# Placement of the next head's key masking in the Vector engine's per-head schedule of a fused attention, routed-expert and LayerNorm kernel

A Trainium2 kernel in raw Bass, reviewed for correctness before it was run.

## The reference

~~~python
import numpy as np
import jax
import jax.numpy as jnp
def _softmax(x, axis=-1):
    return jax.nn.softmax(x, axis=axis)
def _gelu(x):
    return jax.nn.gelu(x, approximate=True)
def _silu(x):
    return jax.nn.silu(x)
def _sigmoid(x):
    return jax.nn.sigmoid(x)
def _layernorm(x, axis=-1, eps=1e-05):
    m = jnp.mean(x, axis=axis, keepdims=True)
    v = jnp.var(x, axis=axis, keepdims=True)
    return (x - m) / jnp.sqrt(v + eps)
def _scatter_add(tgt, idx, src, axis=0):
    return tgt.at[idx].add(src)
def _segment_sum(src, seg, n):
    return jax.ops.segment_sum(src, seg, n)
kernel_name = 'mk_seq_postln_d1_jaxref_r8_cc7ee3'
def setup_inputs(seed: int=0):
    np.random.seed(seed)
    _w = jnp.asarray
    def _L0_attn_setup():
        import jax, jax.numpy as jnp
        import numpy as np
        EMBED_DIM = 128
        NUM_HEADS = 16
        HEAD_DIM = EMBED_DIM // NUM_HEADS
        WL_CHANNELS = 16
        BATCH = 1
        SEQ = 128
        KERR = 2.7e-18 * 1000000.0
        SCALE = 1.0 / np.sqrt(HEAD_DIM)
        W_INIT = 0.02
        key = jax.random.key(seed)
        ks = jax.random.split(key, 7)
        x = jax.random.normal(ks[0], (BATCH, SEQ, EMBED_DIM), dtype=jnp.float32)
        Wq = jax.random.normal(ks[1], (EMBED_DIM, EMBED_DIM), dtype=jnp.float32) * W_INIT
        Wk = jax.random.normal(ks[2], (EMBED_DIM, EMBED_DIM), dtype=jnp.float32) * W_INIT
        Wv = jax.random.normal(ks[3], (EMBED_DIM, EMBED_DIM), dtype=jnp.float32) * W_INIT
        Wo = jax.random.normal(ks[4], (EMBED_DIM, EMBED_DIM), dtype=jnp.float32) * W_INIT
        bq = jnp.zeros((EMBED_DIM,), jnp.float32)
        bk = jnp.zeros((EMBED_DIM,), jnp.float32)
        bv = jnp.zeros((EMBED_DIM,), jnp.float32)
        bo = jnp.zeros((EMBED_DIM,), jnp.float32)
        phase_modulators = jax.random.normal(ks[5], (WL_CHANNELS, NUM_HEADS), dtype=jnp.float32)
        interference_weights = jnp.ones((WL_CHANNELS,), jnp.float32)
        return {'x': x, 'Wq': Wq, 'bq': bq, 'Wk': Wk, 'bk': bk, 'Wv': Wv, 'bv': bv, 'Wo': Wo, 'bo': bo, 'phase_modulators': phase_modulators, 'interference_weights': interference_weights}
    _L0_attn_in = _L0_attn_setup()
    def _L0_ffn_setup():
        import jax, jax.numpy as jnp
        import numpy as np
        TOP_K = 2
        key = jax.random.key(seed)
        ks = jax.random.split(key, 5)
        B, T, D, F, E = (2, 256, 128, 512, 8)
        x = jax.random.normal(ks[0], (B, T, D), dtype=jnp.float32)
        router_w = jax.random.normal(ks[1], (D, E + 1), dtype=jnp.float32) * 0.02
        router_b = jax.random.normal(ks[2], (E + 1,), dtype=jnp.float32) * 0.02
        w1 = jax.random.normal(ks[3], (E, D, F), dtype=jnp.float32) * 0.02
        w2 = jax.random.normal(ks[4], (E, F, D), dtype=jnp.float32) * 0.02
        return {'x': x, 'router_w': router_w, 'router_b': router_b, 'w1': w1, 'w2': w2}
    _L0_ffn_in = _L0_ffn_setup()
    _d = {'L0_attn_x': _L0_attn_in['x'], 'L0_attn_Wq': _L0_attn_in['Wq'], 'L0_attn_bq': _L0_attn_in['bq'], 'L0_attn_Wk': _L0_attn_in['Wk'], 'L0_attn_bk': _L0_attn_in['bk'], 'L0_attn_Wv': _L0_attn_in['Wv'], 'L0_attn_bv': _L0_attn_in['bv'], 'L0_attn_Wo': _L0_attn_in['Wo'], 'L0_attn_bo': _L0_attn_in['bo'], 'L0_attn_phase_modulators': _L0_attn_in['phase_modulators'], 'L0_attn_interference_weights': _L0_attn_in['interference_weights'], 'L0_ffn_router_w': _L0_ffn_in['router_w'], 'L0_ffn_router_b': _L0_ffn_in['router_b'], 'L0_ffn_w1': _L0_ffn_in['w1'], 'L0_ffn_w2': _L0_ffn_in['w2']}
    _x0 = _d['L0_attn_x']
    _d['L0_attn_x'] = jax.random.normal(jax.random.fold_in(jax.random.key(seed), 1), (4, 1024, 128), dtype=_x0.dtype)
    del _x0
    return _d
def reference(L0_attn_x, L0_attn_Wq, L0_attn_bq, L0_attn_Wk, L0_attn_bk, L0_attn_Wv, L0_attn_bv, L0_attn_Wo, L0_attn_bo, L0_attn_phase_modulators, L0_attn_interference_weights, L0_ffn_router_w, L0_ffn_router_b, L0_ffn_w1, L0_ffn_w2):
    def _L0_attn_ref(x, Wq, bq, Wk, bk, Wv, bv, Wo, bo, phase_modulators, interference_weights):
        import jax, jax.numpy as jnp
        import numpy as np
        EMBED_DIM = 128
        NUM_HEADS = 16
        HEAD_DIM = EMBED_DIM // NUM_HEADS
        WL_CHANNELS = 16
        BATCH = 1
        SEQ = 128
        KERR = 2.7e-18 * 1000000.0
        SCALE = 1.0 / np.sqrt(HEAD_DIM)
        W_INIT = 0.02
        B, S, E = x.shape
        H, D = (NUM_HEADS, HEAD_DIM)
        def proj(W, b):
            y = jnp.einsum('bse,ef->bsf', x, W) + b
            return y.reshape(B, S, H, D).transpose(0, 2, 1, 3)
        Q = proj(Wq, bq)
        K = proj(Wk, bk)
        V = proj(Wv, bv)
        cos_pm = jnp.cos(phase_modulators)
        def wl_step(acc, wl):
            cpm, iw = wl
            m = cpm[None, :, None, None]
            Qw = Q * m
            Kw = K * m
            scores = jnp.einsum('bhqd,bhkd->bhqk', Qw, Kw) * SCALE
            scores = scores * jnp.cos(KERR * scores * scores)
            attn = jax.nn.softmax(scores, axis=-1)
            out = jnp.einsum('bhqk,bhkd->bhqd', attn, V)
            return (acc + out * iw, None)
        acc0 = jnp.zeros((B, H, S, D), x.dtype)
        acc, _ = jax.lax.scan(wl_step, acc0, (cos_pm, interference_weights))
        combined = acc / WL_CHANNELS
        combined = combined.transpose(0, 2, 1, 3).reshape(B, S, E)
        return jnp.einsum('bse,ef->bsf', combined, Wo) + bo
    def _L0_ffn_ref(x, router_w, router_b, w1, w2):
        import jax, jax.numpy as jnp
        import numpy as np
        TOP_K = 2
        E = w1.shape[0]
        logits = x @ router_w + router_b
        probs = jax.nn.softmax(logits, axis=-1)
        top_v, top_i = jax.lax.top_k(probs, TOP_K)
        gates = jnp.sum(jax.nn.one_hot(top_i, E + 1, dtype=x.dtype) * top_v[..., None], axis=-2)
        h = jax.nn.gelu(jnp.einsum('btd,edf->ebtf', x, w1), approximate=False)
        y = jnp.einsum('ebtf,efd->ebtd', h, w2)
        out = jnp.einsum('bte,ebtd->btd', gates[..., :E], y) + gates[..., E:] * x
        return out
    x = L0_attn_x
    x = _layernorm(x + _L0_attn_ref(x, L0_attn_Wq, L0_attn_bq, L0_attn_Wk, L0_attn_bk, L0_attn_Wv, L0_attn_bv, L0_attn_Wo, L0_attn_bo, L0_attn_phase_modulators, L0_attn_interference_weights), axis=-1)
    x = _layernorm(x + _L0_ffn_ref(x, L0_ffn_router_w, L0_ffn_router_b, L0_ffn_w1, L0_ffn_w2), axis=-1)
    return x
_drawn_inputs = setup_inputs
def setup_inputs(seed=0):
    import zlib
    import numpy as np
    out = dict(_drawn_inputs(seed))
    spreads = {'L0_attn_bq': (0.0, 0.8),
     'L0_attn_bk': (0.0, 0.8),
     'L0_attn_bv': (0.0, 0.375),
     'L0_attn_bo': (0.0, 0.1),
     'L0_attn_interference_weights': (1.0, 0.6)}
    factors = {'L0_attn_Wq': 8.0,
     'L0_attn_Wk': 8.0,
     'L0_attn_Wv': 8.0,
     'L0_attn_Wo': 2.925,
     'L0_attn_phase_modulators': 8.0,
     'L0_ffn_router_w': 6.429,
     'L0_ffn_router_b': 8.0,
     'L0_ffn_w1': 5.623,
     'L0_ffn_w2': 5.541}
    for name, (base, spread) in spreads.items():
        noise = np.random.default_rng([zlib.crc32(name.encode()), seed]).standard_normal(out[name].shape)
        drawn = base * np.exp(spread * noise) if base else spread * noise
        out[name] = jnp.asarray(drawn.astype(out[name].dtype))
    for name, factor in factors.items():
        out[name] = (out[name] * factor).astype(out[name].dtype)
    return out
~~~

## The kernel before

This version deadlocked:

~~~text
DeadlockException: Deadlock detected!
simulate(): machine quiescent with 40 timeline(s) still parked — deadlock:
  core 0 I-173: parked on SemWait { wait: SyncWait { sync_type: semaphore, id: 148, ant_name: Some("tile_hidden"), wait_mode: sem_ge_reg, wait_value: None, wait_reg: Some("SP_tmp_170") }, receive_overhead_ns: 0 }
  core 0 I-2871: parked on DeviceAcquire { device: Engine { engine: PE, component: WAIT_STAGE }, role: OTHER, parts: DeviceParts { mask: 65535, mode: 0 } }
  core 0 I-2871: parked on SemWait { wait: SyncWait { sync_type: semaphore, id: 132, ant_name: Some("pv_read"), wait_mode: sem_ge_reg, wait_value: None, wait_reg: Some("PE_tmp_2821") }, receive_overhead_ns: 29 }
  core 0 I-2872: parked on DeviceAcquire { device: Engine { engine: PE, component: WAIT_STAGE }, role: OTHER, parts: DeviceParts { mask: 65535, mode: 0 } }
  core 0 I-2873: parked on DeviceAcquire { device: Engine { engine: PE, component: WAIT_STAGE }, role: OTHER, parts: DeviceParts { mask: 65535, mode: 0 } }
  core 0 I-2874: parked on DeviceAcquire { device: Engine { engine: PE, component: WAIT_STAGE }, role: OTHER, parts: DeviceParts { mask: 65535, mode: 0 } }
  core 0 I-2875: parked on DeviceAcquire { device: Engine { engine: PE, component: WAIT_STAGE }, role: OTHER, parts: DeviceParts { mask: 65535, mode: 0 } }
  core 0 I-2876: parked on DeviceAcquire { device: Engine { engine: PE, component: WAIT_STAGE }, role: OTHER, parts: DeviceParts { mask: 65535, mode: 0 } }
[cut]
~~~

Parts that the change does not touch are left out, as marked.

~~~python
from contextlib import ExitStack
import numpy as np
import concourse.bass as bass
from concourse import mybir
FP32 = mybir.dt.float32
I32 = mybir.dt.int32
ALU = mybir.AluOpType
ACT = mybir.ActivationFunctionType
AX = mybir.AxisListType
P = 128
B, S, E = 4, 1024, 128
H, D, W = 16, 8, 16
NE, F, NR = 8, 512, 9
KT = S // P
HALF = 512
NH = B * H
VC = 32
G = 4
QG = S // G
NCH = 2 * W
CK = KT // 2
SLOTS = 4
GT = 4
NG = B * S // (GT * P)
FC = F // P
TAIL = KT // GT
PAIRS = NH // 2
FIRST_PAIR = H // 2
SCALE = 1.0 / np.sqrt(D)
KERR = 2.7e-18 * 1000000.0
EPS = 1e-5
SAFE_SCORE = 9000.0
SAFE_PRODUCT = SAFE_SCORE / (SCALE * D)
MAGIC = 1.5 * 2.0 ** 23
TWO_PI = (6.28125, 0.0019352436065673828, 6.357301884918343e-08)
PI = 3.1415925
RSQRT_SEED = float(0x5F3759DF)
# ... lines 38 to 40 left out
VSTEPS = 10
START = 1
SP_FULLS, SP_FREES = KT + 2, KT + 1
def build(nc, x, wq, bq, wk, bk, wv, bv, wo, bo, pm, iw, rw, rb, w1, w2, out):
    qt_dram = nc.dram_tensor("qt_scratch", (B, P, S), FP32, kind="Internal").ap()
    kt_dram = nc.dram_tensor("kt_scratch", (B, P, S), FP32, kind="Internal").ap()
    v_dram = nc.dram_tensor("v_scratch", (B, P, KT, E), FP32, kind="Internal").ap()
    att_dram = nc.dram_tensor("att_scratch", (B * S // P, P, E), FP32, kind="Internal").ap()
# ... lines 49 to 51 left out
    with ctx:
        def sb(name, shape, dt=FP32):
            return ctx.enter_context(nc.sbuf_tensor(name, shape, dt))
        def ps(name, shape):
            return ctx.enter_context(nc.psum_tensor(name, shape, FP32))
        def sem(name):
            return ctx.enter_context(nc.semaphore(name))
# ... lines 59 to 119 left out
        CONST_DMAS = 12
# ... lines 121 to 380 left out
        def scalar_main(act):
# ... lines 382 to 384 left out
            def quads(n, first, last):
                with act.Fori(first, last) as quad:
                    for i in range(8):
# ... lines 388 to 394 left out
                        apart(act)
                        cols = CK * S - (HALF if half == 1 and w2 == 1 else 0)
                        nc.scalar.activation(ring[:, i % SLOTS, 0:cols],
                                             scores[:, bass.ds(n % 2, 1), half * CK:(half + 1) * CK, :].rearrange("p o k s -> p (o k s)")[:, 0:cols],
# ... lines 399 to 412 left out
        def score_tile(pe, m, k, first=False, slot_read=None):
            if k == 0:
                pe.wait_ge(km_ready, m + 1)
                if not first:
                    pe.wait_ge(sc_free, SP_FREES * m)
            elif k == 1:
                if not first:
                    pe.wait_ge(diff_ready, KT * m)
            else:
                pe.wait_ge(sc_free, SP_FREES * m + k - 1)
            if slot_read is not None:
                pe.wait_ge(*slot_read)
            for half in range(2):
# ... lines 426 to 440 left out
        def weigh_values(pe, n, buf, pair, half):
            if pair == 0 and half == 0:
                pe.wait_ge(vh_ready, n + 1)
            pe.wait_ge(probs_ready, NCH * n + 4 * pair + 2 * half + 2 + START)
            for k in range(CK):
                for g in range(G):
                    qh, w2 = g // 2, g % 2
                    col = k * S + qh * HALF
                    probs = ring[:, 2 * half + w2, col:col + HALF]
                    if half == 1 and k == CK - 1 and g == G - 1:
                        pe.wait_ge(vexp_step, VSTEPS * (8 * n + pair + 1))
                        probs = vprobs[:, pair % 2, :]
                    last = nc.tensor.matmul(pv[g * VC:(g + 1) * VC, pair % 2, :], vh[:, buf, half * CK + k, :], probs,
                                            start=(half == 0 and k == 0), stop=(half == 1 and k == CK - 1))
            last.then_inc(slot_free, 2)
        def transpose_numer(pe, n, quad):
# ... lines 457 to 478 left out
                pe.wait_ge(tile_w1, 16 * (i + 1))
                pe.wait_ge(sc_free, SP_FREES * (m + 1))
                pe.wait_ge(diff_ready, KT * (m + 1))
            elif k >= 2:
                pe.wait_ge(tile_hidden_copied, 4 * i + k - 1)
            for j in range(2 * FC):
                col = (2 * FC * k + j) * P
                last = nc.tensor.matmul(sc[:, k % 2, j * P:(j + 1) * P], tile_w[:, col:col + P], tile_x1T[:, :], start=True, stop=True)
            last.then_inc(tile_hidden, 1)
        def tile_part_two(pe, i, nxt, wi):
            if wi == 0:
                pe.wait_ge(tile_w2, 16 * (i + 1))
                pe.wait_ge(tile_gelu, i + 1)
                pe.wait_ge(diff_ready, KT * (nxt + 1 if nxt is not None else NH))
            for e in (2 * wi, 2 * wi + 1):
                for c in range(FC):
                    col = (e * FC + c) * P
                    last = nc.tensor.matmul(sc[:, 1, e * P:(e + 1) * P], tile_h[:, col:col + P], tile_w[:, col:col + P],
                                            start=(c == 0), stop=(c == FC - 1))
            if wi == 3:
                last.then_inc(tile_products, 1)
        def head_products(pe, n, nxt, tile_no=None, part=0):
            buf = 1 if part == 2 else 0
            for quad in range(4):
                for wi in range(4):
                    if quad == 2 and wi == 0 and part == 1 and tile_no is not None:
                        tile_router(pe, tile_no)
                    if wi == 0 and quad:
                        pe.wait_ge(pv_read, 8 * n + 2 * quad - 1)
                    weigh_values(pe, n, buf, 2 * quad + wi // 2, wi % 2)
                    if wi == 0 and quad:
                        if quad == 2 and part == 1 and tile_no is not None:
                            pe.wait_ge(tile_logits_made, tile_no + 1)
                        transpose_numer(pe, n, quad - 1)
                    at = 4 * quad + wi
                    if nxt is not None:
                        if at == 0 and tile_no is not None:
                            score_tile(pe, nxt, 0, slot_read=(tile_hidden_copied, 4 * tile_no + 3) if part == 2 else None)
                            score_tile(pe, nxt, 1, slot_read=(tile_hidden_copied, 4 * tile_no + 4) if part == 2 else (tile_added, tile_no + START))
                        elif at < 4:
                            score_tile(pe, nxt, 2 * at)
                            score_tile(pe, nxt, 2 * at + 1)
                        elif at == 8:
                            transpose_colmax(pe, nxt)
                        elif at == 9:
                            broadcast_rowmax(pe, nxt)
                    if tile_no is not None and part == 1:
                        if quad == 1 and wi:
                            if wi == 1:
                                tile_attention(pe, tile_no, n)
                            elif wi == 2:
                                tile_projection(pe, tile_no)
                            else:
                                tile_transpose(pe, tile_no)
                        elif 11 <= at < 15:
                            tile_slice(pe, tile_no, nxt, at - 11)
                    if tile_no is not None and part == 2 and 11 <= at < 15:
                        tile_part_two(pe, tile_no, nxt, at - 11)
            transpose_numer(pe, n, 3)
        def tensor_main(pe):
            pe.wait_ge(qk_loaded, 32)
            for k in range(KT):
                score_tile(pe, 0, k, first=True)
            transpose_colmax(pe, 0)
            broadcast_rowmax(pe, 0)
            with pe.Fori(0, FIRST_PAIR) as i:
                head_products(pe, 2 * i, 2 * i + 1, part=1)
                head_products(pe, 2 * i + 1, 2 * i + 2, part=2)
            with pe.Fori(0, PAIRS - FIRST_PAIR - 1) as i:
                n = 2 * (i + FIRST_PAIR)
                head_products(pe, n, n + 1, i, 1)
                head_products(pe, n + 1, n + 2, i, 2)
            head_products(pe, NH - 2, NH - 1, PAIRS - FIRST_PAIR - 1, 1)
            head_products(pe, NH - 1, None, PAIRS - FIRST_PAIR - 1, 2)
        def mask_keys(dve, m, first=False):
            if not first:
                dve.wait_ge(sc_full, SP_FULLS * m - 1)
            dve.wait_ge(qk_loaded, 32 * (m // H + 1) if not first else 32)
            nc.vector.tensor_scalar(km[:, :], kt_[:, :], headmask[:, bass.ds(m % H, 1)], None, ALU.mult).then_inc(km_ready, 1)
        def copy_scores(dve, m, k):
            dve.wait_ge(sc_full, SP_FULLS * m + k + 1)
            nc.vector.tensor_copy(scores[:, bass.ds(m % 2, 1), k, :].rearrange("p o s -> p (o s)"), sc[:, k % 2, :]).then_inc(sc_free, 1)
        def column_max(dve, m, r):
            dve.wait_ge(sc_free, SP_FREES * m + KT)
            apart(dve)
            last = nc.vector.tensor_reduce(colmax[:, r * QG:(r + 1) * QG],
                                           scores[:, bass.ds(m % 2, 1), :, r * QG:(r + 1) * QG].rearrange("p o k q -> p (o q) k"),
                                           axis=AX.X, op=ALU.max)
            if r == G - 1:
                last.then_inc(colmax_ready, 1)
        def row_max(dve, m):
            dve.wait_ge(sc_full, SP_FULLS * m + KT + 1)
            nc.vector.tensor_reduce(rowmax[:, :], sc[:, 0, :].rearrange("p (t k) -> p t k", k=P), axis=AX.X,
                                    op=ALU.max).then_inc(sc_free, 1)
        def subtract_max(dve, m, k):
            if k == 0:
                dve.wait_ge(sc_full, SP_FULLS * (m + 1))
            tile_ = scores[:, bass.ds(m % 2, 1), k, :].rearrange("p o s -> p (o s)")
            nc.vector.tensor_tensor(tile_, tile_, sc[:, 1, :], ALU.subtract).then_inc(diff_ready, 1)
        def exponentials(dve, m, pair, first=False):
            base = VSTEPS * (8 * m + pair)
            y = scores[:, bass.ds(m % 2, 1), KT - 1, HALF:S].rearrange("p o s -> p (o s)")
            rest, power, probs = vrest[:, :], vpower[:, :], vprobs[:, pair % 2, :]
            then = stepper(dve, vexp_step, base, [0])
            dve.wait_ge(diff_ready, KT * (m + 1))
            if not first:
                dve.wait_ge(vexp_step, base)
            apart(dve)
            then(nc.vector.tensor_scalar(rest, y, scales_log2[:, bass.ds((2 * pair + 1) * H + m % H, 1)], EXP2_LOW, ALU.mult, ALU.max))
            then(nc.vector.tensor_scalar(power, rest, MAGIC, None, ALU.add))
            then(nc.vector.scalar_tensor_tensor(rest, power, -MAGIC, rest, ALU.add, ALU.subtract))
            then(nc.vector.tensor_scalar(power.bitcast(I32), power, -(MAGIC - 127.0), 2.0 ** 23, ALU.add, ALU.mult))
            then(nc.vector.tensor_scalar(probs, rest, -EXP2[4], EXP2[3], ALU.mult, ALU.add))
            then(nc.vector.tensor_tensor(probs, probs, rest, ALU.mult))
            for coefficient in (-EXP2[2], EXP2[1], -EXP2[0]):
                then(nc.vector.scalar_tensor_tensor(probs, probs, coefficient, rest, ALU.add, ALU.mult))
            nc.vector.scalar_tensor_tensor(probs, probs, 1.0, power, ALU.add, ALU.mult).then_inc(vexp_step, 1)
        def copy_numer(dve, n, quad, pair):
            dve.wait_ge(slot_free, SLOTS + NCH * n + 8 * quad + 4 * (pair + 1))
            dve.wait_ge(tr_full, 4 * n + quad + START)
            nc.vector.tensor_copy(numer[:, pair, :], pv[:, pair, :]).then_inc(pv_read, 1)
        def normalise(dve, n, quad):
            dve.wait_ge(tr_full, 4 * n + quad + 1 + START)
            blocks = tr[:, :, :].rearrange("p a (m c) -> p (a m) c", c=VC)
            nc.vector.reciprocal(recip[:, :], blocks[:, :, D]).then_inc(norm_step, 1)
            dve.wait_ge(norm_step, 8 * n + 2 * quad + 1)
            nc.vector.tensor_tensor(coef[:, :], recip[:, :],
                                    wl_wide[:, 2 * quad:2 * quad + 2, :, :].rearrange("p a t w -> p (a t w)"),
                                    ALU.mult).then_inc(norm_step, 1)
            dve.wait_ge(norm_step, 8 * n + 2 * quad + 2)
            nc.vector.tensor_tensor(parts[:, 2 * quad:2 * quad + 2, :, :, :].rearrange("p a t w d -> p (a t w) d"), blocks[:, :, 0:D],
                                    coef[:, :].rearrange("p (g o) -> p g o", o=1).to_broadcast([P, 32, D]),
                                    ALU.mult).then_inc(tr_read, 1)
        def sum_wavelengths(dve, n):
            dve.wait_ge(tr_read, 4 * (n + 1) + START)
            dve.wait_ge(att_stored, 32 * (n // H) + START)
            nc.vector.tensor_reduce(att[:, :, bass.ds((n % H) * D, D)], parts[:, :, :, :, :].rearrange("p a t w d -> p t d a w"),
                                    axis=AX.XY, op=ALU.add).then_inc(att_made, 1)
        def tile_part_one_vector(dve, i, step, then):
            if step == 0:
                dve.wait_ge(tile_in, 32 * (i + 1))
                dve.wait_ge(tile_attT_ready, i + 1)
                nc.vector.tensor_copy(tile_attT[:, :], tr[:, 0, 0:P]).then_inc(tile_attT_made, 1)
                then(nc.vector.tensor_tensor(tile_z[:, :], tile_x[:, :], bo_sb[:, :], ALU.add))
            elif step == 1:
                dve.wait_ge(tile_y, i + 1)
                then(nc.vector.tensor_tensor(tile_z[:, :], tile_z[:, :], tr[:, 1, 0:E], ALU.add))
                layer_norm(then, tile_z[:, :], tile_x1[:, :], 1, t_norm, dve).then_inc(tile_x1_made, 1)
            elif step == 2:
                dve.wait_ge(tile_x1T_ready, i + 1)
                nc.vector.tensor_copy(tile_x1T[:, :], tr[:, 0, 0:P]).then_inc(tile_x1T_made, 1)
            elif step == 3:
                dve.wait_ge(tile_logits, i + 1)
                then(nc.vector.tensor_tensor(t_lg, tr[:, 1, 0:NR].rearrange("p (t r) -> p t r", r=NR), over_tiles(rb_sb, 1), ALU.add))
                then(nc.vector.tensor_reduce(t_four[0], t_lg, axis=AX.X, op=ALU.max))
                nc.vector.tensor_tensor(t_lg, t_lg, wide(t_four[0], 1), ALU.subtract).then_inc(tile_logits_made, 1)
        def copy_hidden(dve, i, k):
            dve.wait_ge(tile_hidden, 4 * i + k + 1)
            if k == 0:
                dve.wait_ge(tile_products, i + START)
            nc.vector.tensor_copy(tile_h[:, k * S:(k + 1) * S], sc[:, k % 2, :]).then_inc(tile_hidden_copied, 1)
        def tile_gates(dve, i, then):
            dve.wait_ge(tile_exp, i + 1)
            route(then, t_route, t_four, 1)
            then(nc.vector.scalar_tensor_tensor(tile_z[:, :], tile_x1[:, :], t_route[6][:, 0, NE:NE + 1], tile_x1[:, :], ALU.mult, ALU.add))
        def tile_finish(dve, i, then):
            dve.wait_ge(tile_products, i + 1 + START)
            for e in range(NE - 1):
                then(nc.vector.scalar_tensor_tensor(tile_z[:, :], sc[:, 1, e * P:(e + 1) * P], t_route[6][:, 0, e:e + 1],
                                                    tile_z[:, :], ALU.mult, ALU.add))
            e = NE - 1
            nc.vector.scalar_tensor_tensor(tile_z[:, :], sc[:, 1, e * P:(e + 1) * P], t_route[6][:, 0, e:e + 1],
                                           tile_z[:, :], ALU.mult, ALU.add).then_inc(tile_added, 1)
            dve.wait_ge(tile_added, i + 1 + START)
            dve.wait_ge(tile_out_free, i + START)
            layer_norm(then, tile_z[:, :], tile_out[:, :], 1, t_norm, dve).then_inc(tile_done, 1)
        def vector_head(dve, n, nxt, i=None, part=0, then=None, keys_for=None):
            shares = {2 * p - 1: p for p in range(1, 8)}
            if nxt is not None:
                dve.wait_ge(probs_ready, NCH * n + START)
            for quad in range(4):
                for wi in range(4):
                    if quad == 2 and wi == 0 and part == 1:
                        tile_part_one_vector(dve, i, 3, then)
                    if wi == 0 and quad:
                        normalise(dve, n, quad - 1)
                    if wi % 2 == 1:
                        copy_numer(dve, n, quad, wi // 2)
                    at = 4 * quad + wi
                    if nxt is not None:
                        if at < 4:
                            copy_scores(dve, nxt, 2 * at)
                            copy_scores(dve, nxt, 2 * at + 1)
                        elif at < 8:
                            column_max(dve, nxt, at - 4)
                        elif at == 8:
                            row_max(dve, nxt)
                        elif at < 11:
                            for k in range(4 * (at - 9), 4 * (at - 8)):
                                subtract_max(dve, nxt, k)
                            if at == 10 and keys_for is not None:
                                mask_keys(dve, keys_for)
                    if quad == 1 and wi and part == 1:
                        tile_part_one_vector(dve, i, wi - 1, then)
                    if 11 <= at < 15 and part == 1:
                        copy_hidden(dve, i, at - 11)
                    if at == 14 and part == 2:
                        tile_finish(dve, i, then)
                    if quad == 1 and wi == 2 and part == 2:
                        tile_gates(dve, i, then)
                    if at in shares:
                        exponentials(dve, n, shares[at])
                    elif nxt is not None and at == 15:
                        exponentials(dve, nxt, 0)
            normalise(dve, n, 3)
            sum_wavelengths(dve, n)
        def vector_main(dve):
            mask_keys(dve, 0, first=True)
            for k in range(KT):
                copy_scores(dve, 0, k)
            for r in range(G):
                column_max(dve, 0, r)
            row_max(dve, 0)
            for k in range(KT):
                subtract_max(dve, 0, k)
            mask_keys(dve, 1)
            exponentials(dve, 0, 0, first=True)
            with dve.Fori(0, H) as n:
                vector_head(dve, n, n + 1, keys_for=n + 2)
            def pair(i, last):
                n = 2 * (i + FIRST_PAIR)
                counted = [0]
                then = stepper(dve, tile_step, TILE_STEPS * i, counted)
                vector_head(dve, n, n + 1, i, 1, then, keys_for=None if last else n + 2)
                vector_head(dve, n + 1, None if last else n + 2, i, 2, then, keys_for=None if last else n + 3)
                assert counted[0] == TILE_STEPS, counted
            with dve.Fori(0, PAIRS - FIRST_PAIR - 1) as i:
                pair(i, False)
            pair(PAIRS - FIRST_PAIR - 1, True)
        TILE_STEPS = 60
        gen_masked, gen_scores, gen_read = sem("gen_masked"), sem("gen_scores"), sem("gen_read")
        gen_step = sem("gen_step")
        gen_sine, gen_exp = sem("gen_sine"), sem("gen_exp")
        gen_angle, gen_shifted = sem("gen_angle"), sem("gen_shifted")
        gen_weighed = sem("gen_weighed")
        gen_tr, gen_tr_read, gen_pv = sem("gen_tr"), sem("gen_tr_read"), sem("gen_pv")
        g_raw, g_s, g_x, g_n, g_t, g_c = (scores[:, 0, i, :] for i in range(6))
        g_acc = scores[:, 0, 6, :]
        g_pT = scores[:, 0, 7, :]
        g_p = scores[:, 1, 0, :]
        g_max, g_neg, g_z, g_coef = (rowmax[:, i:i + 1] for i in range(4))
        GEN_STEPS = 11
        def sync_general(sp):
            with sp.Fori(0, B) as b:
                sp.wait_ge(att_made, H * KT * b + START)
                load_qk(sp, b)
                load_v(sp, b)
                sp.wait_ge(att_made, H * KT * (b + 1) + START)
                store_att(sp, b)
        def tensor_general(pe):
            with pe.Fori(0, NH) as n:
                with pe.Fori(0, KT) as t:
                    j = n * KT + t
                    pe.wait_ge(gen_masked, j + 1)
                    for half in range(2):
                        cols = slice(half * HALF, (half + 1) * HALF)
                        last = nc.tensor.matmul(sc[:, 0, cols], km[:, 0:P], kt_[:, cols], start=True, stop=True)
                    last.then_inc(gen_scores, 1)
                    pe.wait_ge(gen_weighed, 2 * W * (j + 1))
                    for k in range(KT):
                        last = nc.tensor.transpose(sc[:, 1, k * P:(k + 1) * P], g_acc[:, k * P:(k + 1) * P], ident[:, :])
                    last.then_inc(gen_tr, 1)
                    pe.wait_ge(gen_tr_read, j + 1)
                    for k in range(KT):
                        last = nc.tensor.matmul(pv[:, 0, 0:D], g_pT[:, k * P:(k + 1) * P],
                                                vv[:, k, bass.ds((n % H) * D, D)], start=(k == 0), stop=(k == KT - 1))
                    last.then_inc(gen_pv, 1)
        def scalar_general(act):
            with act.Fori(0, NH * KT) as j:
                with act.Fori(0, W) as w:
                    act.wait_ge(gen_angle, j * W + w + 1)
                    nc.scalar.activation(g_c, g_t, ACT.Sin, scale=0.5).then_inc(gen_sine, 1)
                    act.wait_ge(gen_shifted, j * W + w + 1)
                    nc.scalar.activation(g_p, g_t, ACT.Exp, bias=g_neg, accum_out=g_z).then_inc(gen_exp, 1)
        def vector_general(dve):
            with dve.Fori(0, NH) as n:
                with dve.Fori(0, KT) as t:
                    j = n * KT + t
                    dve.wait_ge(qk_loaded, 32 * (n // H + 1))
                    dve.wait_ge(v_loaded, 16 * (n // H + 1))
                    dve.wait_ge(gen_scores, j + START)
                    nc.vector.tensor_scalar(km[:, 0:P], qt[:, bass.ds(t * P, P)], headmask[:, bass.ds(n % H, 1)], None,
                                            ALU.mult).then_inc(gen_masked, 1)
                    dve.wait_ge(gen_scores, j + 1 + START)
                    nc.vector.tensor_copy(g_raw, sc[:, 0, :])
                    dve.wait_ge(gen_tr, j + START)
                    nc.vector.memset(g_acc, 0.0).then_inc(gen_read, 1)
                    with dve.Fori(0, W) as w:
                        dve.wait_ge(gen_read, j + 1)
                        i = j * W + w
                        done = i * GEN_STEPS
                        nc.vector.tensor_scalar(g_s, g_raw, scales[:, bass.ds(w * H + n % H, 1)], None, ALU.mult).then_inc(gen_step, 1)
                        dve.wait_ge(gen_step, done + 1)
                        nc.vector.scalar_tensor_tensor(g_x, g_s, KERR, g_s, ALU.mult, ALU.mult).then_inc(gen_step, 1)
                        dve.wait_ge(gen_step, done + 2)
                        nc.vector.tensor_scalar(g_n, g_x, 1.0 / (2.0 * np.pi), MAGIC, ALU.mult, ALU.add).then_inc(gen_step, 1)
                        dve.wait_ge(gen_step, done + 3)
                        nc.vector.tensor_scalar(g_n, g_n, MAGIC, None, ALU.subtract).then_inc(gen_step, 1)
                        src = g_x
                        for part_no, part in enumerate(TWO_PI):
                            dve.wait_ge(gen_step, done + 4 + part_no)
                            nc.vector.scalar_tensor_tensor(g_t, g_n, -part, src, ALU.mult, ALU.add).then_inc(gen_step, 1)
                            src = g_t
                        dve.wait_ge(gen_step, done + 7)
                        nc.vector.tensor_scalar(g_t, g_t, PI, -PI, ALU.min, ALU.max).then_inc(gen_angle, 1)
                        dve.wait_ge(gen_sine, i + 1)
                        nc.vector.tensor_tensor(g_x, g_c, g_c, ALU.mult).then_inc(gen_step, 1)
                        dve.wait_ge(gen_step, done + 8)
                        nc.vector.tensor_scalar(g_x, g_x, -2.0, 1.0, ALU.mult, ALU.add).then_inc(gen_step, 1)
                        dve.wait_ge(gen_step, done + 9)
                        nc.vector.tensor_tensor(g_t, g_s, g_x, ALU.mult).then_inc(gen_step, 1)
                        dve.wait_ge(gen_step, done + 10)
                        nc.vector.tensor_reduce(g_neg, g_t, axis=AX.X, op=ALU.max, negate=True).then_inc(gen_shifted, 1)
                        dve.wait_ge(gen_exp, i + 1)
                        nc.vector.reciprocal(g_max, g_z).then_inc(gen_step, 1)
                        dve.wait_ge(gen_step, done + 11)
                        nc.vector.tensor_tensor(g_coef, g_max, wl_weight[:, bass.ds(w, 1)], ALU.mult).then_inc(gen_weighed, 1)
                        dve.wait_ge(gen_weighed, 2 * i + 1)
                        nc.vector.scalar_tensor_tensor(g_acc, g_p, g_coef, g_acc, ALU.mult, ALU.add).then_inc(gen_weighed, 1)
                        dve.wait_ge(gen_weighed, 2 * i + 2)
                        apart(dve)
                    dve.wait_ge(gen_tr, j + 1 + START)
                    nc.vector.tensor_copy(g_pT, sc[:, 1, :]).then_inc(gen_tr_read, 1)
                    dve.wait_ge(gen_pv, j + 1)
                    dve.wait_ge(att_stored, 32 * (n // H) + START)
                    nc.vector.tensor_copy(att[:, bass.ds((t % 4) * 2 + t // 4, 1), bass.ds((n % H) * D, D)].rearrange("p o d -> p (o d)"),
                                          pv[:, 0, 0:D]).then_inc(att_made, 1)
        weights = ring[:, :, :].rearrange("p s c -> p (s c)")
        w1_sb = weights[:, 0:NE * F].rearrange("p (e f) -> p e f", f=F)
        w2_sb = weights[:, NE * F:2 * NE * F].rearrange("p (e c d) -> p e c d", e=NE, d=E)
        pool_area = scores[:, :, :, :].rearrange("p a k s -> p (a k s)")
        def area(i, n=1):
            return pool_area[:, i * HALF:(i + n) * HALF]
        tiles = lambda a: a.rearrange("p (t e) -> p t e", e=E)
        xg, ag, aT, z, x1, x1T, z2, yo = (area(i) for i in range(8))
        hT = area(8, 2 * FC).rearrange("p (a c t) -> p a c t", a=2, t=HALF)
        g_norm = norm_views(area(16), GT)
        g_route = route_views(area(17), GT)
        lg, ex, gates = g_route[0], g_route[1], g_route[6]
        g_four = [area(18)[:, i * GT:(i + 1) * GT] for i in range(3)]
        ff_weights = sem("ff_weights")
        ff_in = sem("ff_in")
        ff_attT, ff_attT_made = sem("ff_attT"), sem("ff_attT_made")
        ff_y, ff_x1, ff_x1T, ff_x1T_made = sem("ff_y"), sem("ff_x1"), sem("ff_x1T"), sem("ff_x1T_made")
        ff_logits, ff_logits_made, ff_exp = sem("ff_logits"), sem("ff_logits_made"), sem("ff_exp")
        ff_hidden, ff_gelu = sem("ff_hidden"), sem("ff_gelu")
        ff_expert, ff_added = sem("ff_expert"), sem("ff_added")
        ff_step = sem("ff_step")
        ff_out, ff_stored = sem("ff_out"), sem("ff_stored")
        def sync_ff(sp, groups):
            first = NG - groups
            def load(g):
                sp.dma_start(tiles(xg), x_tiles[bass.ds((g + first) * GT, GT)].rearrange("t p e -> p t e")).then_inc(ff_in, 16)
                sp.dma_start(tiles(ag), att_dram[bass.ds((g + first) * GT, GT)].rearrange("t p e -> p t e")).then_inc(ff_in, 16)
            def store(g):
                sp.dma_start(out_tiles[bass.ds((g + first) * GT, GT)].rearrange("t p e -> p t e"), tiles(yo)).then_inc(ff_stored, 16)
            sp.wait_ge(att_stored, 32 * B + START)
            load(0)
            sp.dma_start(w1_sb.rearrange("p e f -> p (e f)"), w1.rearrange("d e f -> d (e f)")).then_inc(ff_weights, 16)
            sp.dma_start(w2_sb.rearrange("p e c d -> p (e c d)"), w2.rearrange("p e c d -> p (e c d)")).then_inc(ff_weights, 16)
            with sp.Fori(1, groups) as g:
                sp.wait_ge(ff_x1, g + START)
                load(g)
                sp.wait_ge(ff_out, g)
                store(g - 1)
            sp.wait_ge(ff_out, groups)
            store(groups - 1)
            sp.wait_ge(ff_stored, 16 * groups + START)
        def hidden(pe, g, e):
            for c in range(FC):
                i = e * FC + c
                if i < 4:
                    pe.wait_ge(ff_gelu, NE * FC * g + START)
                else:
                    pe.wait_ge(ff_gelu, NE * FC * g + i - 3 + START)
                nc.tensor.matmul(sc[:, (i // 2) % 2, (i % 2) * HALF:(i % 2 + 1) * HALF], w1_sb[:, e, c * P:(c + 1) * P], x1T,
                                 start=True, stop=True).then_inc(ff_hidden, 1)
        def expert_out(pe, g, e):
            pe.wait_ge(ff_gelu, NE * FC * g + (e + 1) * FC + START)
            pe.wait_ge(ff_added, (NE * g + e - 1 if e >= 1 else NE * g) + START)
            for t in range(GT):
                for c in range(FC):
                    last = nc.tensor.matmul(tr[:, e % 2, t * P:(t + 1) * P], hT[:, e % 2, c, t * P:(t + 1) * P], w2_sb[:, e, c, :],
                                            start=(c == 0), stop=(c == FC - 1))
            last.then_inc(ff_expert, 1)
        def tensor_ff(pe, groups):
            with pe.Fori(0, groups) as g:
                pe.wait_ge(ff_in, 32 * (g + 1))
                for t in range(GT):
                    last = nc.tensor.transpose(pv[:, 0, t * P:(t + 1) * P], tiles(ag)[:, t, :], ident[:, :])
                last.then_inc(ff_attT, 1)
                pe.wait_ge(ff_attT_made, g + 1)
                for t in range(GT):
                    last = nc.tensor.matmul(pv[:, 1, t * P:(t + 1) * P], aT[:, t * P:(t + 1) * P], wo_sb[:, :], start=True, stop=True)
                last.then_inc(ff_y, 1)
                pe.wait_ge(ff_x1, g + 1 + START)
                for t in range(GT):
                    last = nc.tensor.transpose(pv[:, 0, t * P:(t + 1) * P], tiles(x1)[:, t, :], ident[:, :])
                last.then_inc(ff_x1T, 1)
                pe.wait_ge(ff_x1T_made, g + 1)
                for t in range(GT):
# ... lines 890 to 897 left out
        def scalar_ff(act, groups):
            with act.Fori(0, groups) as g:
                act.wait_ge(ff_logits_made, g + 1)
                nc.scalar.activation(ex, lg, ACT.Exp).then_inc(ff_exp, 1)
                for i in range(NE * FC):
                    act.wait_ge(ff_hidden, NE * FC * g + i + 1)
                    if i // FC >= 2 and i % FC == 0:
                        act.wait_ge(ff_expert, NE * g + i // FC - 1 + START)
                    elif i % FC == 0:
# ... lines 907 to 945 left out
        FF_STEPS = 53
# ... lines 947 to 1000 left out
_INS = ["L0_attn_x", "L0_attn_Wq", "L0_attn_bq", "L0_attn_Wk", "L0_attn_bk", "L0_attn_Wv", "L0_attn_bv",
# ... lines 1002 to 1010 left out
def kernel(**inputs):
# ... lines 1012 to 1015 left out
    for name in _INS:
        a = lay_out(name, inputs[name])
        arrays[f"in_{name}"] = a
        args.append(nc.dram_tensor(f"in_{name}", a.shape, mybir.dt.from_np(a.dtype), kind="ExternalInput").ap())
    args.append(nc.dram_tensor("out", (B, S, E), FP32, kind="ExternalOutput").ap())
# ... lines 1021 to 1024 left out
~~~

## The change

The Vector engine prepares `km`, the masked keys of head `n + 2`, while head `n` is being weighed. The change issues that masking in the last of the head's sixteen steps, after the hidden-layer copies of the interleaved expert tile and just before the next head's first exponentials. At a batch boundary the masking waits for the next batch's keys and queries. Placing it later lets the tile's first-layer slices finish, and the sync engine move on to that load, before the Vector engine blocks.

~~~diff
--- before.py
+++ after.py
@@ -675,18 +675,18 @@
                             row_max(dve, nxt)
                         elif at < 11:
                             for k in range(4 * (at - 9), 4 * (at - 8)):
                                 subtract_max(dve, nxt, k)
-                            if at == 10 and keys_for is not None:
-                                mask_keys(dve, keys_for)
                     if quad == 1 and wi and part == 1:
                         tile_part_one_vector(dve, i, wi - 1, then)
                     if 11 <= at < 15 and part == 1:
                         copy_hidden(dve, i, at - 11)
                     if at == 14 and part == 2:
                         tile_finish(dve, i, then)
                     if quad == 1 and wi == 2 and part == 2:
                         tile_gates(dve, i, then)
+                    if at == 15 and keys_for is not None:
+                        mask_keys(dve, keys_for)
                     if at in shares:
                         exponentials(dve, n, shares[at])
                     elif nxt is not None and at == 15:
                         exponentials(dve, nxt, 0)
~~~

## The check

The check is the build for the chip, then a run in the instruction-level simulator with its race detector on. The run must end, and the outputs must be finite and agree with the reference within bounds. The ways it can end:

A. it passes
B. a data race: two accesses to the same memory (SBUF, PSUM or DRAM) that nothing orders, a PSUM bank conflict among them
C. a semaphore race: a wait that different increments can meet, or an increment or clear that is not ordered with a wait and can change what the wait sees
D. deadlock or hang: instructions wait on each other for ever, whether the build finds the cycle, the simulator stops, or the run times out
E. NaN or inf turns up in an output or on the way
F. wrong values: finite, but they differ from the reference by more than the check allows
G. a read of memory that was never written or still holds another tile's data, or an access out of bounds
H. the build refuses the kernel: no space, an operand or instruction that the hardware rules do not allow, or a check of the builder such as low-precision accumulation
I. the chip stops the program with an error

## The review, before the run

**The cycle being removed.** `mask_keys(n + 2)` waits `qk_loaded >= 32 * (m // H + 1)`. That wait needs a new load only when `n + 2` is a multiple of 16, so at n = 14, 30 and 46. At n = 30 and 46 a tile is in flight and head `n` is its part 1.

In the old order the Vector engine stopped at step 10, before `copy_numer(n, 2, 1)` at step 11. PE issues tile slice 0 at step 11. At step 12 it most likely stops in `transpose_numer(n, 2)`, whose body is cut, for the second `pv_read` of quad 2. `tile_hidden` then stays at 4i+1 while SP waits for the tile's hidden slices. If SP queues the Q/K load behind that wait, the three engines close a ring. This agrees with the reported parks on `tile_hidden` and `pv_read`.

**New order at the boundary.** By step 15 the Vector engine has passed `copy_hidden` at steps 11 to 14. The last of these waits `tile_hidden >= 4i+4`, so SP's hidden wait must already be satisfiable. PE slices 2 and 3 need `tile_hidden_copied` of 4i+1 and 4i+2, which come from copies 0 and 1 at steps 11 and 12. `copy_numer(n, 3, 1)` precedes the mask in step 15, so PE's final `transpose_numer(n, 3)` has its input. No PE work of head `n` needs the new mask.

**Consumers of the mask.** `score_tile(n + 2, 0)` waits `km_ready >= m + 1` in head `n + 1`, step 0. Before that point PE needs probabilities of head `n + 1`. Their differences were made at steps 9 and 10, so ACT does not depend on the mask. PE needs `exponentials(nxt, 0)` only at step 1, and the Vector engine issues it right after the mask. No new cycle appears here.

**`km` overwrite.** The wait `sc_full >= 10m - 1` with m = n+2 covers the eight score tiles and the column-maximum transpose of head `n + 1`. That is the value `row_max` already waited for at step 8. PE's reads of the old `km` are finished.

**`kt_` and `qt` reload.** Mask 31 now runs at head 29, step 15. It still precedes `score_tile(31)` in head 30, because PE waits on `km_ready`. An SP reload guarded by head 31's scores therefore remains ordered after it. That guard is in cut lines, and the change does not weaken it.

**Counts.** There is one mask per head, as before. Two are issued in the prologue, 16 in the first loop, two per pair in 23 trips, and none in the last pair, which gives 64. `mask_keys` uses neither `then` nor `vexp_step`, so `TILE_STEPS` and `VSTEPS` do not move. In the odd head of a pair `n + 3` is odd, so it never starts a batch.

**Banks.** `sc` use is unchanged. Slices wait on `sc_free` and `diff_ready`, and the next scores wait on `tile_hidden_copied` 4i+3 and 4i+4. `tile_added` protects `sc[:, 1]` afterwards.

**`vprobs`.** `exponentials(nxt, 0)` still follows `copy_numer` at step 15. That copy proves PE finished pair 6, the last reader of slot 0.

**Numerics and layout.** The moved instruction has the same operands and the same values. Nothing new is left unwritten, and no space or operand rule changes.

**Least trusted place.** This is SP's order in the cut lines, after its `tile_hidden` wait. If the next batch's Q/K load also sits behind `tile_done` of the same tile, the run stops again. `tile_done` comes from `tile_finish` in head `n + 1`, step 14, while the Vector engine waits in head `n`, step 15. `score_tile(n + 2, 0)` in head `n + 1` needs those keys anyway, so a workable SP order must place the load before any wait on that `tile_done`. The move fits a load queued after the second weight transfer. A smaller doubt is that heads after 30 have not yet been shown to run.

Chances: A 0.67, B 0.04, C 0.03, D 0.18, E 0.01, F 0.04, G 0.01, H 0.01, I 0.01.

Forecast: A

## The result

The version passed the check. It also gave the right result on a Trainium2 chip.

## Why

**What the earlier run decides.** The two versions differ only in where `mask_keys(dve, keys_for)` stands. With the mask in step 10 the run stopped, with SP parked on `tile_hidden` and PE on `pv_read`. With it in step 15 the run ends with right results. So the old place of that wait was needed for the deadlock.

**The old ring, in code order.** `mask_keys` waits `qk_loaded` for `32 * (m // H + 1)`, so a new load is needed only when m = n + 2 starts a batch. With a tile in flight the first such head is n = 30, tile i = 7.

- The Vector engine reaches the mask in step 10. `copy_numer(30, 2, 1)` and `copy_hidden(7, 0)` come after it, in step 11.
- PE issues slice 0 in step 11, after `diff_ready >= 256` from step 10. In step 12 `transpose_numer(n, quad - 1)` comes before slice 1. The explicit wait `8 * n + 2 * quad - 1` = 245 is met by the copy in step 9. The blocking `pv_read` wait is then probably in the transpose, whose body is cut.
- `tile_hidden` stays at 29. SP, waiting for more, has not reached the load.

So the Vector engine waits for SP, SP for PE and PE for the Vector engine. The printed report does not show the Vector engine's park or the trip, and SP's order is cut, so the trip and the full ring are inferred.

**Why step 15 is free of it.** The last `copy_hidden`, in step 14, waits `tile_hidden >= 4 * i + k + 1` = 4i + 4. Every slice of the tile is then done before the mask. `copy_numer(n, 3, 1)` also precedes the mask in step 15, so PE's closing `transpose_numer(pe, n, 3)` has its input. The pass shows that SP's load is not queued behind `tile_done` of the same tile, nor behind the attention sum of head n + 1. The Vector engine makes both only after this mask.

**Why it is not too late.** PE's `pe.wait_ge(km_ready, m + 1)` for m = n + 2 stands in head n + 1, step 0. The mask precedes that on the Vector engine, in head n. One slip would break this: a mask after `copy_scores(dve, nxt, 0)` of head n + 1. There the Vector engine would wait for scores that PE cannot start without that mask (not run).

**Overwriting `km`.** `dve.wait_ge(sc_full, SP_FULLS * m - 1)` equals 10(n + 1) + 9, the value `row_max` already waited for in step 8. The eight score tiles of head n + 1 that read the old `km` are finished.

**Reading `kt_` before its reload.** The mask for head 31 now runs in head 29, step 15, and the scores of head 31 wait for it through `km_ready`. A reload guarded by those scores is ordered after the read. The guard is cut. The clean race detector says that some guard holds.

**Counts.** Two masks stand in the prologue, 16 in the first loop and 46 in 23 pair trips. That is 64, one per head. The mask does not call `then`, so `assert counted[0] == TILE_STEPS, counted` is untouched. `exponentials(dve, nxt, 0)` still follows `copy_numer` of step 15. Its `slot_free` wait covers all 32 increments of head n, so `vprobs` slot 0 is free.

**Not settled.** Step 15 need not be the earliest safe place. Slices 2 and 3 need only the copies of steps 11 and 12, so a mask late in step 12 may also work (not run).

## On a chip

The chip gave the right result here, which settles the case that was run. The Trainium skill's page on DMA bandwidth and descriptors says that DMAs in flight on one semaphore can fill a count before the earlier data has landed. `qk_loaded` counts 32 per batch, so its wait is sound only if no later batch's load is issued before the earlier data has landed, and the lines that ensure this are cut.

## The review in hindsight

The review was right. The deciding step was to find that the new wait comes after every piece of Vector work that SP's hidden wait depends on: "The last of these waits `tile_hidden >= 4i+4`, so SP's hidden wait must already be satisfiable." It then checked the other side, that the first consumer of the mask is in head n + 1, step 0. Those are the two sides on which the move had to be checked.

It also placed the remaining risk correctly, in SP's unprinted order, and gave a reason to expect the load ahead of any wait on the tile's `tile_done`. The run bore that out.

One remark at the end rests on inference: "heads after 30 have not yet been shown to run" treats head 30 as the place of the earlier stop. The report names no trip. Head 30 was counted out of the code as the first boundary with a tile in flight.

## What to carry to other kernels

When a wait on a slow producer is moved inside an in-order engine's stream, find two bounds. It must come after all work on that engine which the producer's own queue waits for ahead of the awaited work, directly or through a third engine, and before the first instruction on that engine that needs the result back. Work both out at the trips where the wait really blocks, here the batch boundaries, since on the other trips it is already met and hides the ring.
